# A change to a kernel

A Trainium2 kernel in raw Bass. Each change is traced through the code before it is run; then its result is given, and at the end why.

## The inputs

From the reference program:

~~~python
kernel_name = 'mk_adaln_ffn_d1_seqx_r4_ede8f9'
_drawn_inputs = setup_inputs
def setup_inputs(seed: int=0):
    np.random.seed(seed)
    _w = jnp.asarray
    def _rec_inputs():
        import jax
        import jax.numpy as jnp
        _rk = jax.random.key(seed)
        x = -0.000125 + 0.9999 * jax.random.normal(jax.random.fold_in(_rk, 1), (32, 256, 256), jnp.float32)
        _lenS = 256 - jax.random.randint(jax.random.fold_in(_rk, 7), (32,), 0, max(1, 256 // 4) + 1, jnp.int32)
        _lenS2 = 256 - jax.random.randint(jax.random.fold_in(_rk, 8), (32,), 0, max(1, 256 // 4) + 1, jnp.int32)
        cond_1024 = 0.00513981 + 1.0024 * jax.random.normal(jax.random.fold_in(_rk, 11), (32, 256), jnp.float32)
        return (x, cond_1024)
    x, cond_1024 = _rec_inputs()
    def _L0_cond_setup():
        import jax, jax.numpy as jnp
        import numpy as np
        IN_FEATURES = 256
        OUT_FEATURES = 256
        BATCH = 32
        SEQ = 256
        EPS = 1e-08
        key = jax.random.key(seed)
        k1, k2, k3 = jax.random.split(key, 3)
        Efou = jax.random.normal(k1, (BATCH, SEQ, IN_FEATURES), dtype=jnp.float32)
        y = jax.random.normal(k2, (BATCH, IN_FEATURES), dtype=jnp.float32)
        weight = jax.random.normal(k3, (IN_FEATURES, OUT_FEATURES), dtype=jnp.float32)
        return {'Efou': Efou, 'y': y, 'weight': weight}
    _L0_cond_all = _L0_cond_setup()
    _L0_cond_in = {k: v for k, v in _L0_cond_all.items() if k in ('weight',)}
    del _L0_cond_all
    def _L0_ffn_setup():
        import jax, jax.numpy as jnp
        import numpy as np
        B, S, D = (4, 512, 256)
        EXP = 4
        H = EXP * D
        E = 8
        TOP_K = 2
        key = jax.random.key(seed)
        ks = jax.random.split(key, 8)
        scale1 = 1.0 / np.sqrt(D)
        scale2 = 1.0 / np.sqrt(H)
        x = jax.random.normal(ks[0], (B, S, D), dtype=jnp.float32)
        W1 = jax.random.uniform(ks[1], (E, D, H), jnp.float32, -scale1, scale1)
        b1 = jax.random.uniform(ks[2], (E, H), jnp.float32, -scale1, scale1)
        W2 = jax.random.uniform(ks[3], (E, H, D), jnp.float32, -scale2, scale2)
        b2 = jax.random.uniform(ks[4], (E, D), jnp.float32, -scale2, scale2)
        Wr = jax.random.uniform(ks[5], (D, E), jnp.float32, -scale1, scale1)
        br = jax.random.uniform(ks[6], (E,), jnp.float32, -scale1, scale1)
        return {'input_emb': x, 'W1': W1, 'b1': b1, 'W2': W2, 'b2': b2, 'Wr': Wr, 'br': br}
    _L0_ffn_all = _L0_ffn_setup()
    _L0_ffn_in = {k: v for k, v in _L0_ffn_all.items() if k in ('W1', 'b1', 'W2', 'b2', 'Wr', 'br')}
    del _L0_ffn_all
    return {'x': x, 'cond_1024': cond_1024, 'L0_cond_weight': _L0_cond_in['weight'], 'L0_ffn_W1': _L0_ffn_in['W1'], 'L0_ffn_b1': _L0_ffn_in['b1'], 'L0_ffn_W2': _L0_ffn_in['W2'], 'L0_ffn_b2': _L0_ffn_in['b2'], 'L0_ffn_Wr': _L0_ffn_in['Wr'], 'L0_ffn_br': _L0_ffn_in['br']}
def setup_inputs(seed=0):
    import zlib
    import numpy as np
    out = dict(_drawn_inputs(seed))
    spreads = {}
    factors = {'L0_ffn_b1': 5.447, 'L0_ffn_b2': 4.419}
    for name, (base, spread) in spreads.items():
        noise = np.random.default_rng([zlib.crc32(name.encode()), seed]).standard_normal(out[name].shape)
        drawn = base * np.exp(spread * noise) if base else spread * noise
        out[name] = jnp.asarray(drawn.astype(out[name].dtype))
    for name, factor in factors.items():
        out[name] = (out[name] * factor).astype(out[name].dtype)
    return out
~~~

## The kernel

This version passes the check below. Parts that the changes do not touch are left out, as marked.

~~~python
import concourse.bass as bass
from concourse import mybir
from contextlib import ExitStack
def bass_adaln_moe_ffn(
    nc: bass.Bass,
    x: bass.AP,
    xT: bass.AP,
    condT: bass.AP,
    w: bass.AP,
    wT: bass.AP,
    wr: bass.AP,
    br: bass.AP,
# ... lines 13 to 17 left out
):
# ... lines 19 to 26 left out
    P = 128
    T, D = x.shape
    DC = D // P
    B = condT.shape[2]
    S = T // B
    ST = S // P
# ... lines 33 to 40 left out
    Q = (out.shape[0] - T) // P
    TB = Q * P
    UNITS = TOPK * T // P
    QB = 2
    TBT = QB * P
    NA = -(-(UNITS - 2 * E) // Q)
    LEFT = UNITS + E - 1 - Q * NA
    MAXB = NA + (LEFT + E) // QB
    NSC = Q * NA + QB * (MAXB - NA)
    MOVED = (Q - QB) * NA
    N_SPARE = -(-(NSC + Q) // Q)
    NHALF = -(-LEFT // QB)
    NJ = -(-T // TB)
    ZW = D + E
    EPS = 1e-8
    LAG = 2
    LAG_WIDE = 3
    NHP = 3
    NHX = 4
    HP = 2
    U = 8
# ... lines 62 to 67 stand in the diff
    D_PIECES = (0, 4, 8, 16, 24, 32)
    GT = U * ST
    NG = NT // GT
    HT = NT // 2
    N_PICK = 17
    FAR = -3.0e38
    NOWHERE = 1024.0
    JW = 2 * E * 2
    TG = P // JW
    NTG = NT // TG
    HG = NTG // 2
    BG = 512 // P
    NSEG = 3 * E
    NJ1 = T // 2 // TB
    N1 = -(-(TOPK * T // 2 - E * (TB - 1)) // TB)
    NSC1 = N1 * Q
    NB_MIN = NA + -(-(UNITS - Q * NA) // QB)
    ACT_HI = (3, 6, 7)
# ... lines 86 to 88 left out
    LATE_DVE = tuple(g for g in range(HG, NTG) if g not in LATE_ACT)
    HB = B // 2
# ... lines 91 to 94 left out
    AT_COLUMN = HB + 12
    INIT = 8
    z_rows = nc.dram_tensor("z_rows", (T + TB, ZW), f32, kind="Internal").ap()
    d_rows = nc.dram_tensor("d_rows", (B, ZW), f32, kind="Internal").ap()
    ctx = ExitStack()
    with ctx:
        def sb(name, shape, dt, stack=ctx):
            return stack.enter_context(nc.sbuf_tensor(name, shape, dt))
        def sem(name):
            return ctx.enter_context(nc.semaphore(name))
# ... lines 105 to 117 left out
        ident_r = sb("ident_r", [P, P], f32r)
# ... lines 119 to 127 left out
        early_row_hot = [sb(f"early_row_hot{g}", [P, TG, TOPK, P], bf16, early) for g in range(HG)]
# ... lines 129 to 133 left out
        cond_sb = sb("cond_sb", [P, DC, B], f32)
        ys = sb("ys", [P, DC, B], f32)
        ys2 = sb("ys2", [P, DC, B], f32)
        wr_sb = sb("wr_sb", [P, DC, E], f32)
        v = sb("v", [P, DC, B], f32)
        root = sb("root", [P, DC, B], f32)
        tables = sb("tables", [P, 1], f32)
        rough = sb("rough", [P, DC, B], f32)
        fix = sb("fix", [P, DC, B], f32)
        dT = sb("dT", [P, DC, B], f32)
# ... lines 144 to 155 left out
        before = sb("before", [P, P], bf16)
# ... lines 157 to 213 left out
        d_sb = sb("d_sb", [B, ZW], f32, stage_a)
# ... lines 215 to 226 left out
        h = [sb(f"h{i}", [P, TB], f32, stage_b) for i in range(NHP)]
        h_hi = [sb(f"h_hi{i}", [P, TB], f32r, stage_b) for i in range(NHX)]
        h_lo = [sb(f"h_lo{i}", [P, TB], f32r, stage_b) for i in range(NHX)]
        z_hi = sb("z_hi", [P, DC, TB], f32r, stage_b)
        z_lo = sb("z_lo", [P, DC, TB], f32r, stage_b)
        y = [sb("y0", [P, Q, D], f32, stage_b), y_other]
        b2_r = sb("b2_r", [P, Q, D], f32, stage_b)
        row_hot = [sb(f"row_hot{g}", [P, TG, TOPK, P], bf16, stage_b) for g in range(HG)]
# ... lines 235 to 239 left out
        col_hot_early = sb("col_hot_early", [P, HG, NSC1], bf16, stage_b)
# ... lines 241 to 247 left out
        psum = ctx.enter_context(nc.psum_tensor("psum", [P, 8, 512], f32))
        bank = [psum[:, i, :] for i in range(8)]
        d_ps, dr_ps = bank[0], bank[1]
        m_ps = [bank[2 + c] for c in range(DC)]
        m_late_ps = [bank[3][:, 0:HB * E], bank[2][:, 0:HB * E]]
        z_ps = [psum[:, (4 + ST * u) % 8:(4 + ST * u) % 8 + ST, 0:ZW] for u in range(NZ)]
        def z_at(b):
            return z_ps[b % NZ if b < HB else (b + 1) % 2]
        side = bank[2]
        rank_ps = side[:, 0:E * HT].rearrange("p (e n) -> p e n", e=E)
        total_ps = side[:, E * HT:2 * E * HT].rearrange("p (e n) -> p e n", e=E)
        col_ps, table_ps = side[:, 0:NTG], side[:, NTG:NTG + NSC]
        pick_ps = bank[3].rearrange("p (k n e) -> p k n e", k=4, e=E)
        prefer_ps, bias_ps, tie_ps, rest_ps = [pick_ps[:, k] for k in range(4)]
        rank_sum_ps = bank[3][:, 0:HT * E].rearrange("p (n e) -> p n e", e=E)
        over_ps = bank[3][:, HT * E:HT * E + 2 * TOPK * HT].rearrange("p (a k n) -> p a k n", a=2, k=TOPK)
        row_ps = bank[3][:, HT * E + 2 * TOPK * HT:HT * E + 3 * TOPK * HT].rearrange("p (k n) -> p k n", k=TOPK)
        ahead_ps = total_ps.bitcast(i32)
        n_rows = HT * E + 3 * TOPK * HT
        count_ps, full_ps = bank[3][:, n_rows:n_rows + E], bank[3][:, n_rows + E:n_rows + 2 * E]
        def part_at(g):
            if g == HG - 1:
                return bank[3][:, 0:P]
            into = [bank[0], bank[1], side, side][g // BG]
            return into[:, (g % BG) * P:(g % BG + 1) * P]
        def parts_before(g):
            if g == HG - 1:
                return HG
            return min((g // BG + 1) * BG, HG - 1) if g < HG else (g // BG + 1) * BG
        h_ps = [bank[i] for i in range(HPT)]
        y_ps = [bank[NHP + q] for q in range(Q)]
        zt_ps = [bank[NHP + Q + c] for c in range(DC)]
        s_in_cond = sem("s_in_cond")
        s_in_w = sem("s_in_w")
        s_in_wT = sem("s_in_wT")
        s_in_wr = sem("s_in_wr")
        s_bias = sem("s_bias")
        s_const = sem("s_const")
        s_ys = sem("s_ys")
        s_sum = sem("s_sum")
        s_v = sem("s_v")
        s_root = sem("s_root")
        s_tables = sem("s_tables")
        s_d = sem("s_d")
        s_dr = sem("s_dr")
        s_m = sem("s_m")
        s_drow = sem("s_drow")
        s_dst = sem("s_dst")
        s_drep = [sem(f"s_drep{g}") for g in range(len(D_PIECES) - 1)]
        s_w = sem("s_w")
        s_x = [sem(f"s_x{g}") for g in range(NXS)]
        s_xs = sem("s_xs")
        s_xhi = sem("s_xhi")
        s_xlo = sem("s_xlo")
# ... lines 302 to 329 left out
        s_expert_bias = sem("s_expert_bias")
        s_part = sem("s_part")
        s_psb = sem("s_psb")
        s_tab = sem("s_tab")
        s_dec = sem("s_dec")
        s_early = sem("s_early")
        s_blocks = sem("s_blocks")
        s_idx_early = sem("s_idx_early")
        s_idx = sem("s_idx")
        s_raw = [sem(f"s_raw{k}") for k in range(NQ)]
        s_whi = sem("s_whi")
        s_wlo = sem("s_wlo")
        s_idxg = sem("s_idxg")
        s_idxp = sem("s_idxp")
        s_get = sem("s_get")
        s_first = [sem(f"s_first{q}") for q in range(Q)]
        s_hhi_act = sem("s_hhi_act")
        s_put = sem("s_put")
# ... lines 348 to 353 stand in the diff
        s_h1 = sem("s_h1")
        s_relu = sem("s_relu")
        s_hhi = sem("s_hhi")
        s_hlo = sem("s_hlo")
        s_h2 = sem("s_h2")
        s_rows_done = sem("s_rows_done")
        s_low_sum = sem("s_low_sum")
        s_idx_last = sem("s_idx_last")
        s_y_last = sem("s_y_last")
        s_y = sem("s_y")
        N_CONST = 20
        N_FOLD = 2
        N_BIAS = 2
        N_EARLY = 2
        N_BLOCKS = 5
        def back(c, n=NHP):
            return n if c >= n else c + 1 + (HC - 1 - c) % n
        def tiles_of(b, tail):
# ... lines 372 to 377 left out
        def row_hot_at(g):
            if g < HG:
# ... lines 380 to 383 left out
        def row_of(b):
            return z_row[b % 2] if is_early(b) else z_row[0]
        def y_at(b):
            return y[b % 2] if isinstance(b, int) and b < N1 - 1 else y[0]
        def rows_here(eng, b, tail=False):
            if tail:
                eng.wait_ge(s_get, b * (16 * QB) + 16 * (QB + MOVED - QB))
            elif isinstance(b, int) and b == 0:
                for q in range(Q):
                    eng.wait_ge(s_first[q], 16)
# ... lines 394 to 405 left out
        def expert_of(eng, b):
            if is_early(b):
                eng.wait_ge(s_early, N_EARLY)
                return eng.value_load(early_expert[0:1, b:b + 1], min_val=0, max_val=E - 1)
            if isinstance(b, int):
                eng.wait_ge(s_blocks, N_BLOCKS)
            return eng.value_load(block_expert[0:1, ds(b, 1)], min_val=0, max_val=E - 1)
# ... lines 413 to 418 left out
        def _(sp):
            sp.dma_start(w_sb[:], w.rearrange("(c p) o -> p c o", p=P)).then_inc(s_in_w, 16)
            sp.dma_start(cond_sb[:], condT).then_inc(s_in_cond, 16)
            def load_x(j):
                if j >= NXS:
                    sp.wait_ge(s_xs, (j - NXS + 1) * XG * DC)
                sp.dma_start(x_slot(j), xT[:, :, j * XG * S:(j + 1) * XG * S]).then_inc(s_x[j % NXS], 16)
            load_x(0)
            sp.dma_start(wT_sb[:], wT.rearrange("(c p) i -> p c i", p=P)).then_inc(s_in_wT, 16)
            sp.dma_start(wr_sb[:], wr.rearrange("(c p) e -> p c e", p=P)).then_inc(s_in_wr, 16)
            for j in range(1, NXS):
                load_x(j)
            def store_z(g):
                sp.wait_ge(s_pick, (g + 1) * N_PICK)
                sp.dma_start(z_rows[ds(g * GT * P, GT * P), :].rearrange("(n p) z -> p n z", p=P),
                             z_of_group[g]).then_inc(s_zst[g], 16)
            def load_weights(e, k):
                sp.dma_start(raw[k][:], experts[e, k]).then_inc(s_raw[k], 16)
            sp.dma_start(br_rep[:], br.rearrange("(a e) -> a e", a=1).to_broadcast([P, E])).then_inc(s_bias, 16)
            sp.dma_start(weight_j[:], slot_weight).then_inc(s_bias, 16)
            sp.wait_ge(s_drow, 2)
            sp.dma_start(d_rows, d_sb[:]).then_inc(s_dst, 16)
            sp.wait_ge(s_dst, 16)
            def load_d(i):
                first, end = D_PIECES[i:i + 2]
                if first >= 2 * U:
                    sp.wait_ge(s_z, first - U)
                u = first % (2 * U)
                sp.dma_start(d_rep[:, u // U, u % U:u % U + end - first].rearrange("p b z -> p (b z)"),
# ... lines 448 to 452 left out
            load_d(2)
            load_x(7)
            load_x(8)
            load_x(9)
            load_d(3)
            load_x(10)
            load_x(11)
            load_x(12)
            load_x(13)
            load_d(4)
            store_z(0)
            load_x(14)
            load_x(15)
            store_z(1)
            load_weights(0, 0)
            sp.dma_start(b1_all[:], b1).then_inc(s_expert_bias, 16)
            sp.dma_start(b2_all[:].rearrange("p e d -> p (e d)"),
                         b2.rearrange("(a e) d -> a (e d)", a=1).to_broadcast([P, E * D])).then_inc(s_expert_bias, 16)
# ... lines 471 to 476 stand in the diff
                sp.dma_start(z_rows[T + q * P:T + (q + 1) * P, :], zero[:]).then_inc(s_spare, 16)
            sp.wait_ge(s_early, N_EARLY)
            for g in range(1, NSEG):
                if g == E + 1:
                    sp.wait_ge(s_blocks, N_BLOCKS)
                b = sp.value_load(blocks_to[0:1, g - 1:g], min_val=0, max_val=MAXB)
                for k in range(NQ):
                    sp.wait_ge(s_raw[k], g * 16)
                    sp.wait_ge(s_wlo, b * NQ + k + 1)
                    load_weights(g % E, k)
            for k in range(2):
                sp.wait_ge(s_init[k], INIT // 2 * 16)
            for k in range(NQ):
                sp.wait_ge(s_raw[k], NSEG * 16)
        @block.gpsimd
        def _(pool):
            exact = dict(allow_small_or_imprecise_dtypes=True)
            pool.memset(ident[:], 0.0).then_inc(s_const, 1)
# ... lines 495 to 510 left out
            pool.iota(steps[:], pattern=[[TB, NJ]], base=0, channel_multiplier=0, **exact).then_inc(s_const, 1)
# ... lines 512 to 518 left out
            pool.tensor_copy(ident_r[:], ident[:]).then_inc(s_const, 1)
# ... lines 520 to 522 left out
            def x_lo_of(b):
                pool.wait_ge(s_xhi, b + 1)
                pool.tensor_tensor(out=x_lo[b % NX][:], in0=x_s[b % NS][:], in1=x_hi[b % NX][:].bitcast(f32),
                                   op=ALU.subtract).then_inc(s_xlo, 1)
# ... lines 527 to 549 left out
            for b in range(HB, B):
                folded_weights(b)
            def fetch(b, index, rows):
                for q in range(Q):
                    pool.indirect_dma_start(
                        out=row_of(b)[:, q, :], out_offset=None, in_=rows,
                        in_offset=bass.IndirectOffsetOnAxis(ap=index[:, b * Q + q:b * Q + q + 1], axis=0)
                    ).then_inc(s_get if b else s_first[q], 16)
# ... lines 558 to 569 left out
            def row_free(b):
                pool.wait_ge(s_zt, b + 1)
# ... lines 572 to 643 left out
        def _(act):
            act.wait_ge(s_const, 8)
            act.activation(tables[:], zero[:, 0:1], ACT.Sqrt).then_inc(s_tables, 1)
            def x_s_of(b):
                j = b // XG
                if b % XG == 0:
                    act.wait_ge(s_x[j % NXS], (j // NXS + 1) * 16)
                for c in range(DC):
                    act.activation(x_s[b % NS][:, c, :], x_slot(j)[:, c, (b % XG) * S:(b % XG + 1) * S],
                                   ACT.Copy, scale=ys[:, c, b:b + 1]).then_inc(s_xs, 1)
            def x_hi_of(b):
                act.wait_ge(s_xs, (b + 1) * DC)
                act.activation(x_hi[b % NX][:], x_s[b % NS][:], ACT.Copy).then_inc(s_xhi, 1)
            act.wait_ge(s_ys, 1)
            def z_copy(b):
# ... lines 659 to 662 left out
                act.activation(z_of_group[g][:, u * ST:(u + 1) * ST, :], z_at(b), ACT.Copy).then_inc(s_zcopy, 1)
# ... lines 664 to 666 left out
            x_s_of(0)
            act.wait_ge(s_v, 1)
            act.activation(root[:], v[:], ACT.Sqrt).then_inc(s_root, 1)
            for b in range(HB):
                if b >= NS:
                    act.wait_ge(s_xlo, b - NS + 1)
                if b >= 1:
                    x_s_of(b)
# ... lines 675 to 682 left out
            def aways(n, r, g, half):
                if half == 0 and n >= 1:
                    act.wait_ge(s_rowhot2, n)
                for t in range(half * TG // 2, (half + 1) * TG // 2):
                    for k in range(TOPK):
                        act.activation(away[:, t, k, :], iota_row[:], ACT.Abs,
                                       bias=neg_row[:, k, (g - r * HG) * TG + t:(g - r * HG) * TG + t + 1]
                                       ).then_inc(s_away, 1)
            def row_hot_of(n):
                act.wait_ge(s_part, HG)
# ... lines 693 to 695 left out
            def hot_scaled(r, k):
                act.wait_ge(s_hot, 2 * (r + 1))
                act.activation(hot[:, k, :, 1], hot[:, k, :, 0], ACT.Copy, scale=row_no[:, 0:1]).then_inc(s_hot2, 1)
            def partial_of(g):
                act.wait_ge(s_part, parts_before(g))
                act.activation(partial[:, g * P:(g + 1) * P], part_at(g),
                               ACT.Copy, scale=weight_j[:, g:g + 1]).then_inc(s_psb, 1)
            def col_of_of(r, o, a):
                act.wait_ge(s_column, 2 * r + o + 1)
                tiles = slice(0, NT if r else HT)
                act.activation(col_of[:, tiles, a, :, o], by_tile(column[o][:, :, tiles]), ACT.Copy,
                               bias=float(o)).then_inc(s_colof, 1)
            def weights_hi(b, k, seg, fresh):
# ... lines 709 to 711 left out
                act.activation(w_hi[k][:], raw[k][:], ACT.Copy).then_inc(s_whi, 1)
            def z_hi_of(b, fresh, width=TB):
                act.wait_ge(s_zt, b + 1)
                if not fresh:
                    act.wait_ge(s_h1, b * HC)
                for c in range(DC):
                    act.activation(z_hi[:, c, 0:width], zt_ps[c][:, 0:width], ACT.Copy).then_inc(s_zhi, 1)
# ... lines 719 to 721 left out
            def second_half(b, c):
# ... lines 723 to 755 left out
                if b in (8, 9) and c == 4:
                    for g in range(BG):
                        partial_of(HG + (b - 8) * BG + g)
                if b == 9 and c in (6, 7):
                    col_of_of(1, 0, c - 6)
                if b == 10 and c in (3, 4):
                    col_of_of(1, 1, c - 3)
            def block_of_act(b, fresh, tail=False, final=False):
                wide = tail or is_early(b)
                width, n_h = (TBT, HPT) if tail else (TB, HP)
                e = expert_of(act, b)
# ... lines 767 to 769 left out
                for c in range(HC):
                    act.wait_ge(s_h1, b * HC + c + 1)
                    if not (fresh and c < NHP):
# ... lines 773 to 777 left out
                    act.activation(h[c % NHP][:, 0:width], h_ps[c % n_h][:, 0:width], ACT.Relu,
# ... lines 779 to 783 left out
                    if c == (2 if tail else 1):
                        act.wait_ge(s_rcur, b + 1)
                        for q in range(QB if tail else Q):
                            act.activation(b2_r[:, q, :], b2_all[:, ds(e, 1), :].rearrange("p a d -> p (a d)"),
                                           ACT.Copy, scale=r_cur[:, q:q + 1]).then_inc(s_b2r, 1)
                    if c == 2 and not tail:
                        weights_hi(b, 3, seg, fresh)
                    if c == (5 if wide else 4) and not final:
                        weights_hi(b + 1, 0, seg_next, False)
                    if c == 5 and not wide:
                        weights_hi(b + 1, 1, seg_next, False)
                    if is_early(b):
                        second_half(b, c)
                if final:
                    return
                z_hi_of(b + 1, False, width)
                if wide:
                    weights_hi(b + 1, 1, seg_next, False)
            for b in range(HB, HB + NS - 1):
                act.wait_ge(s_zps, b - NS + 1)
                x_s_of(b)
            for b in range(HB, B - NZ):
                z_copy(b)
                if b in AT_SCALED:
                    hot_scaled(0, AT_SCALED.index(b))
# ... lines 809 to 825 stand in the diff
            z_copy(B - 3)
# ... lines 827 to 833 stand in the diff
            with act.Fori(N1, NA) as b:
                block_of_act(b, False)
            last = last_of(act)
            with act.Fori(NA, last) as b:
                block_of_act(b, False, True)
            block_of_act(last, False, True, True)
        @block.vector
        def _(dve):
            done = {}
            def step(ins, s):
                done[s.name] = done.get(s.name, 0) + 1
                ins.then_inc(s, 1)
                dve.wait_ge(s, done[s.name])
            dve.wait_ge(s_in_cond, 16)
            step(dve.tensor_scalar(ys[:], cond_sb[:], float(D) ** -0.5, None, ALU.mult), s_ys)
            dve.tensor_tensor(out=ys2[:], in0=ys[:], in1=ys[:], op=ALU.mult).then_inc(s_ys, 1)
            dve.wait_ge(s_in_w, 16)
            dve.tensor_tensor(out=w2_sb[:], in0=w_sb[:], in1=w_sb[:], op=ALU.mult).then_inc(s_ys, 1)
            def w_m_lo(u):
                for c in range(DC):
                    dve.tensor_tensor(out=w_m[u][:, 1, c, 0:D], in0=w_sb[:, c, :],
                                      in1=w_m[u][:, 0, c, 0:D].bitcast(f32), op=ALU.subtract).then_inc(s_w, 1)
# ... lines 856 to 861 left out
            step(dve.tensor_scalar(v[:], d_ps[:, 0:DC * B].rearrange("p (c b) -> p c b", c=DC), EPS, None, ALU.add), s_v)
# ... lines 863 to 877 left out
            for c in range(DC):
                dve.tensor_copy(d_sb[:, c * P:(c + 1) * P], dr_ps[0:B, c * P:(c + 1) * P]).then_inc(s_drow, 1)
# ... lines 880 to 883 left out
            for c in range(DC):
                dve.tensor_tensor(out=m_all[:, 1, c, :], in0=m_ps[c][:, 0:HB * E],
                                  in1=m_all[:, 0, c, :].bitcast(f32), op=ALU.subtract).then_inc(s_w, 1)
# ... lines 887 to 896 left out
            def z_of(b):
# ... lines 898 to 901 left out
                dve.tensor_tensor(out=z_of_group[g][:, u * ST:(u + 1) * ST, :], in0=z_at(b),
                                  in1=d_rep[:, g % 2, u:u + 1, :].to_broadcast([P, ST, ZW]), op=ALU.mult).then_inc(s_z, 1)
            def pick_step(n, g):
# ... lines 905 to 919 left out
                if n == 1:
                    dve.wait_ge(s_z, min(g + 1, 2) * U)
                    if g == 2:
                        dve.wait_ge(s_zcopy, B - HB)
# ... lines 924 to 932 left out
                if n == 3:
                    ins = dve.tensor_tensor(out=logit_g, in0=rest, in1=over_e(top), op=ALU.subtract)
# ... lines 935 to 977 left out
            def position(n, r):
# ... lines 979 to 988 left out
                if n == 2:
                    signal(dve.tensor_tensor(out=ahead[:] if r else ahead_ps, in0=incl[r][:], in1=total_ps,
                                             op=ALU.subtract), s_place)
# ... lines 992 to 1007 left out
                if n == 9:
                    dve.scalar_tensor_tensor(out=neg_row[:], in0=over[:, 0], scalar=float(P), in1=place[:],
                                             op0=ALU.mult, op1=ALU.subtract).then_inc(s_negrow, 1)
                    signal(dve.scalar_tensor_tensor(out=row[:] if r else row_ps, in0=over[:, 0], scalar=-float(P),
                                                    in1=place[:], op0=ALU.mult, op1=ALU.add), s_place)
                if n in (10, 11):
                    if r:
                        dve.wait_ge(s_part, HG)
# ... lines 1016 to 1022 left out
            def row_hot_of(r, g):
                if r:
                    dve.wait_ge(s_part, HG)
                t = (g - r * HG) * TG
# ... lines 1027 to 1030 left out
            def full_blocks(n):
                if n == 1:
                    signal(dve.tensor_copy(count_ps, incl[0][:, :, HT - 1]), s_block)
                    return
                last(s_block)
                if n == 2:
                    signal(dve.tensor_tensor(out=more[:, :, 0:NJ1], in0=by_expert(count_ps, NJ1),
                                             in1=steps[:, 1:NJ1 + 1].unsqueeze(1).to_broadcast([P, E, NJ1]), op=ALU.is_ge), s_block)
                if n == 3:
                    signal(dve.tensor_reduce(full_ps, more[:, :, 0:NJ1], AX.X, ALU.add), s_block)
                if n == 4:
                    signal(dve.tensor_tensor_scan(ends[:, 0:E], ones[:, 0:E], full_ps, 0.0, ALU.mult, ALU.add), s_block)
                    dve.tensor_scalar(full_q[:], full_ps, float(Q), None, ALU.mult).then_inc(s_dec, 1)
                if n == 5:
                    signal(dve.tensor_tensor(out=full_from[:], in0=ends[:, 0:E], in1=full_ps, op=ALU.subtract), s_block)
                    signal(dve.tensor_copy(full_e[:], full_ps), s_block)
            def early_tables():
                last(s_block)
                signal(dve.tensor_tensor(out=past[:], in0=blocks[:, 0:N1].unsqueeze(2).to_broadcast([P, N1, E]),
                                         in1=ends[:, 0:E].unsqueeze(1).to_broadcast([P, N1, E]), op=ALU.is_ge), s_block)
# ... lines 1051 to 1056 stand in the diff
                dve.tensor_copy(early_expert[:], ended[:, 0:N1]).then_inc(s_early, 1)
            def first_column(r):
                tiles = slice(0, NT if r else HT)
                n = NT if r else HT
                last(s_block)
                last(s_place)
                signal(dve.scalar_tensor_tensor(out=at_first[:, :, tiles], in0=by_expert(full_from[:], n), scalar=float(Q),
                                                in1=col_i[:, :, tiles], op0=ALU.mult, op1=ALU.add), s_block)
            def beyond(r, o):
                tiles = slice(0, NT if r else HT)
                n = NT if r else HT
                if r:
                    dve.wait_ge(s_colof, 4)
                dve.wait_ge(s_dec, 1)
                signal(dve.scalar_tensor_tensor(out=column[o][:, :, tiles], in0=col_i[:, :, tiles], scalar=float(o),
                                                in1=by_expert(full_q[:], n), op0=ALU.add, op1=ALU.is_ge), s_block)
            def early_column(o):
                last(s_block)
                dve.scalar_tensor_tensor(out=column[o][:, :, 0:HT], in0=column[o][:, :, 0:HT], scalar=NOWHERE,
# ... lines 1076 to 1107 left out
                row_hot_of(0, n - 1)
                full_blocks(n)
            row_hot_of(0, 5)
            row_hot_of(0, 6)
            first_column(0)
            beyond(0, 0)
            beyond(0, 1)
            early_column(0)
            early_column(1)
            dve.wait_ge(s_column, 2)
            dve.tensor_scalar(col_of[:, 0:HT, :, :, 1], by_tile(column[1][:, :, 0:HT]).unsqueeze(2).to_broadcast([P, HT, 2, E]),
                              1.0, None, ALU.add).then_inc(s_colof, 2)
            row_hot_of(0, 7)
            dve.wait_ge(s_colps, 1)
            step(dve.tensor_copy(col_j[:, 0:HG], col_ps[:, 0:HG]), s_colj)
            dve.tensor_tensor(out=col_hot_early[:], in0=iota_col[:, 0:NSC1].unsqueeze(1).to_broadcast([P, HG, NSC1]),
                              in1=col_j[:, 0:HG].unsqueeze(2).to_broadcast([P, HG, NSC1]),
                              op=ALU.is_equal).then_inc(s_colhot, 1)
# ... lines 1126 to 1131 stand in the diff
                if n == 18:
                    position(1, 1)
                if n == 19:
                    position(2, 1)
                if n == 20:
                    position(3, 1)
                if n == 21:
                    position(4, 1)
                if n == 22:
                    position(5, 1)
                if n == 23:
                    position(6, 1)
                if n == 24:
                    position(7, 1)
                if n == 25:
                    position(8, 1)
                if n == 26:
                    position(9, 1)
# ... lines 1150 to 1166 left out
                if n == 36:
                    last(s_block)
                    dve.tensor_tensor(out=late_e[:], in0=nb_e[:], in1=full_e[:], op=ALU.subtract).then_inc(s_block, 1)
                    signal(dve.scalar_tensor_tensor(out=left[:], in0=nb_e[:], scalar=-float(TB), in1=count_e[:],
# ... lines 1171 to 1180 left out
                if n == 37:
                    last(s_block)
                    dve.tensor_tensor_scan(given_to[:], ones[:, 0:E], give[:], 0.0, ALU.mult, ALU.add).then_inc(s_block, 1)
                    signal(dve.tensor_tensor(out=late_e[:], in0=late_e[:], in1=give[:], op=ALU.subtract), s_block)
# ... lines 1185 to 1201 left out
                if n == 39:
                    last(s_block)
                    signal(dve.tensor_tensor(out=late_e[:], in0=ends[:, E:2 * E], in1=ends[:, E - 1:2 * E - 1],
                                             op=ALU.subtract), s_block)
# ... lines 1206 to 1209 left out
                    dve.tensor_tensor(out=jump[:], in0=ends[:, E - 1:2 * E - 1], in1=ends[:, 0:E],
                                      op=ALU.subtract).then_inc(s_block, 1)
                    signal(dve.scalar_tensor_tensor(out=left[:], in0=late_e[:], scalar=-float(TB), in1=count_e[:],
# ... lines 1213 to 1218 left out
                if n == 40:
# ... lines 1220 to 1229 left out
                    signal(dve.scalar_tensor_tensor(out=begin[:], in0=ends[:, 2 * E - 1:NSEG - 1], scalar=float(QB), in1=whole_q[:],
                                                    op0=ALU.mult, op1=ALU.subtract), s_block)
# ... lines 1232 to 1235 left out
                    signal(dve.scalar_tensor_tensor(out=jump_tail[:], in0=jump_tail[:], scalar=float(MOVED), in1=jump[:],
                                                    op0=ALU.add, op1=ALU.subtract), s_block)
# ... lines 1238 to 1285 left out
            def weights_lo(b, k):
                dve.wait_ge(s_whi, b * NQ + k + 1)
                dve.tensor_tensor(out=w_lo[k][:], in0=raw[k][:], in1=w_hi[k][:].bitcast(f32),
                                  op=ALU.subtract).then_inc(s_wlo, 1)
            def z_lo_of(b, width=TB):
                for c in range(DC):
                    dve.wait_ge(s_zhi, b * DC + c + 1)
                    dve.tensor_tensor(out=z_lo[:, c, 0:width], in0=zt_ps[c][:, 0:width], in1=z_hi[:, c, 0:width].bitcast(f32),
                                      op=ALU.subtract).then_inc(s_zlo, 1)
            def take_weights(b, fresh, tail=False):
                tiles = QB if tail else Q
                e = expert_of(dve, b)
# ... lines 1298 to 1300 left out
                dve.tensor_copy(r_next[:, 0:tiles],
                                row_of(b)[:, 0:tiles, ds(e + D, 1)].rearrange("p q a -> p (q a)")).then_inc(s_rnext, 1)
# ... lines 1303 to 1336 left out
            def block_of_dve(b, fresh, tail=False, final=False):
                width = TBT if tail else TB
# ... lines 1339 to 1347 left out
                for c in range(HC):
# ... lines 1349 to 1355 left out
                    else:
                        dve.tensor_copy(h_hi[i][:, 0:width], h[c % NHP][:, 0:width]).then_inc(s_hhi, 1 + given)
                        given = 0
                        dve.wait_ge(s_hhi, b * HC + c + 1)
                    dve.tensor_tensor(out=h_lo[i][:, 0:width], in0=h[c % NHP][:, 0:width], in1=h_hi[i][:, 0:width].bitcast(f32),
                                      op=ALU.subtract).then_inc(s_hlo, 1)
                    if c == (0 if tail else 1):
                        weights_lo(b, 2)
                    if c == (2 if tail else 3):
                        weights_lo(b, 3)
                    if c == (4 if fresh else 3) and not final:
                        take_weights(b + 1, False, tail)
                    if c == (6 if wide else 4) and not final:
                        weights_lo(b + 1, 0)
                    if c == 5 and not wide:
                        weights_lo(b + 1, 1)
                    if is_early(b):
                        for t in TURN.get(c, ()):
                            second_half(b * 5 + t)
                if final:
                    return
# ... lines 1377 to 1386 stand in the diff
                block_of_dve(b, False)
            block_of_dve(NA, False, True)
            last_block = last_of(dve)
            with dve.Fori(NA + 1, last_block) as b:
                block_of_dve(b, False, True)
            block_of_dve(last_block, False, True, True)
            y_of(last_block, s_y_last, True)
            dve.wait_ge(s_put, last_block * (16 * QB) + 16 * (Q + MOVED + QB))
            dve.tensor_copy(r_cur[:], r_next[:]).then_inc(s_rcur, 1)
        @block.tensor
        def _(pe):
            pe.wait_ge(s_ys, 3)
            for oc in range(DC):
                for c in range(DC):
                    ins = pe.matmul(d_ps[:, oc * B:(oc + 1) * B], w2_sb[:, c, oc * P:(oc + 1) * P], ys2[:, c, :],
                                    start=(c == 0), stop=(c == DC - 1))
            ins.then_inc(s_sum, 1)
            pe.wait_ge(s_const, N_CONST)
            pe.wait_ge(s_d, 5)
            for c in range(DC):
                ins = pe.transpose(dr_ps[0:B, c * P:(c + 1) * P], dT[:, c, :], ident[:])
# ... lines 1408 to 1417 left out
            def project_plain(b, tiles=range(ST)):
                if 0 in tiles:
                    pe.wait_ge(s_xs, (b + 1) * DC)
                    pe.wait_ge(s_wf, (b - HB + 1) * N_FOLD)
                    if b < HB + 2:
                        pe.wait_ge(s_z, (b - HB) * 2 + HB - 2)
                    else:
                        pe.wait_ge(s_zcopy, b - HB - 1)
                for j in tiles:
                    for c in range(DC):
                        ins = pe.matmul(z_at(b)[:, j, :], x_s[b % NS][:, c, j * P:(j + 1) * P], w_f[b % NW][:, c, :],
                                        start=(c == 0), stop=(c == DC - 1))
                if ST - 1 in tiles:
                    ins.then_inc(s_zps, 1)
            def project(b):
# ... lines 1433 to 1438 left out
                for j in range(ST):
# ... lines 1440 to 1458 left out
            def parts(r, g):
                if g in LATE_ACT:
                    pe.wait_ge(s_rowhot2, LATE_ACT.index(g) + 1)
                else:
                    pe.wait_ge(s_rowhot, (tuple(range(HG)) + LATE_DVE).index(g) + 1)
                rows = row_hot_at(g)
                if g >= HG + BG:
                    pe.wait_ge(s_psb, HG + BG)
                for t in range(TG):
                    for k in range(TOPK):
                        ins = pe.matmul(part_at(g)[t * JW:(t + 1) * JW, :],
                                        hot[:, k, (g - r * HG) * TG + t].rearrange("p s e o -> p (s e o)"),
                                        rows[:, t, k, :], start=(k == 0), stop=(k == TOPK - 1))
                ins.then_inc(s_part, 1)
            def columns(r):
                pe.wait_ge(s_colof, 4 * (r + 1))
                for g in range(NTG if r else HG):
                    ins = pe.matmul(col_ps[:, g:g + 1],
                                    col_of[:, g * TG:(g + 1) * TG].rearrange("p t s e o -> p (t s e o)"),
                                    ident_bf[:, 0:1], start=True, stop=True)
                ins.then_inc(s_colps, 1)
            def table(r):
                groups, width = (NTG, NSC) if r else (HG, NSC1)
                pe.wait_ge(s_colhot, 1 + 4 * r)
                for g in range(groups):
                    pe.wait_ge(s_psb, g + 1)
                    ins = pe.matmul(table_ps[:, 0:width], partial[:, g * P:(g + 1) * P], (col_hot if r else col_hot_early)[:, g, :],
                                    start=(g == 0), stop=(g == groups - 1))
                ins.then_inc(s_tab, 1)
            for b in range(HB, B - NZ):
                project_plain(b)
                if b == AT_RANK:
                    ranks(0)
                if b == AT_PARTS:
                    pe.wait_ge(s_hot2, TOPK)
                    for g in range(BG):
                        parts(0, g)
# ... lines 1496 to 1508 stand in the diff
                if (b, c) == (7, 6):
                    pe.wait_ge(s_hot2, 2 * TOPK)
                    for g in range(HG, HG + BG):
                        parts(1, g)
                if (b, c) == (8, 6):
                    for g in range(HG + BG, NTG):
                        parts(1, g)
                if (b, c) == (10, 6):
                    pe.wait_ge(s_psb, NTG)
                    columns(1)
                if (b, c) == (11, 7):
                    table(1)
            def transpose_tile(b, q, c):
                return pe.transpose(zt_ps[c][:, q * P:(q + 1) * P].bitcast(f32r),
                                    row_of(b)[:, q, c * P:(c + 1) * P].bitcast(f32r), ident_r[:])
            def transpose_z(b, tail=False):
                rows_here(pe, b, tail)
                for c in range(DC):
                    for q in range(QB if tail else Q):
                        ins = transpose_tile(b, q, c)
                ins.then_inc(s_zt, 1)
# ... lines 1530 to 1535 left out
            def first_product(b, c, fresh, tail):
                width, n_h = (TBT, HPT) if tail else (TB, HP)
# ... lines 1538 to 1542 left out
                for dc in range(DC):
                    if c == 0:
                        pe.wait_ge(s_zlo, b * DC + dc + 1)
                    pe.matmul(hp, w1(w_hi, c, dc), z_hi[:, dc, 0:width], start=(dc == 0), stop=False)
                    pe.matmul(hp, w1(w_hi, c, dc), z_lo[:, dc, 0:width], start=False, stop=False)
                    ins = pe.matmul(hp, w1(w_lo, c, dc), z_hi[:, dc, 0:width], start=False, stop=(dc == DC - 1))
# ... lines 1549 to 1564 left out
            def second_product(b, c, fresh, tail):
                tiles = QB if tail else Q
                pe.wait_ge(s_hlo, b * HC + c + 1)
                if c == 0 and fresh:
                    pe.wait_ge(s_zcopy, B - HB)
# ... lines 1570 to 1582 left out
                            ins.then_inc(s_h2, 1)
                        elif c == HC - 1:
                            ins.then_inc(s_rows_done, 1)
            def block_of_pe(b, fresh, tail=False, final=False):
                lag = LAG_WIDE if tail or is_early(b) else LAG
                for c in range(HC):
                    if c == (4 if fresh else 4 if tail else 2) and not final:
                        transpose_z(b + 1, tail)
                    first_product(b, c, fresh, tail)
                    if c >= lag:
                        second_product(b, c - lag, fresh, tail)
                    if is_early(b):
                        second_half(b, c)
                if final:
                    last_products(b, lag)
                    return
                for c in range(HC - lag, HC):
                    second_product(b, c, fresh, tail)
# ... lines 1601 to 1612 stand in the diff
                block_of_pe(b, False)
            last = last_of(pe)
            with pe.Fori(NA, last) as b:
                block_of_pe(b, False, True)
            block_of_pe(last, False, True, True)
def kernel(**inputs):
    import numpy as _np
    import concourse.bacc as _bacc
    from concourse import mybir as _mybir
    from concourse.bass_utils import run_bass_kernel_spmd as _run
    P = 128
    Q = 3
    a = {k: _np.asarray(v) for k, v in inputs.items()}
    x = a["x"]
    B, S, D = x.shape
    w = a["L0_cond_weight"]
    W1, W2 = a["L0_ffn_W1"], a["L0_ffn_W2"]
    E, _, H = W1.shape
    HC, DC, NQ = H // P, D // P, 4
    q1 = W1.reshape(E, DC, P, NQ, H // NQ).transpose(0, 3, 2, 1, 4).reshape(E, NQ, P, -1)
    q2 = W2.reshape(E, NQ, HC // NQ, P, D).transpose(0, 1, 3, 2, 4).reshape(E, NQ, P, -1)
    arrays = {
        "x": x.reshape(B * S, D),
        "xT": x.reshape(B * S, DC, P).transpose(2, 1, 0),
        "condT": a["cond_1024"].reshape(B, DC, P).transpose(2, 1, 0),
# ... lines 1638 to 1645 left out
    NT = B * S // P
# ... lines 1647 to 1654 left out
    out = nc.dram_tensor("out", (B * S + Q * P, D), _mybir.dt.from_np(x.dtype), kind="ExternalOutput").ap()
    bass_adaln_moe_ffn(nc, *args, out)
    r = _run(nc, [arrays], core_ids=[0])
    return r.results[0]["out"][:B * S].reshape(B, S, D)
~~~

## The check

Each version is built for the chip and then run in the instruction-level simulator with its race detector on. The run must end, and the outputs must be finite and agree with the reference within bounds. A version can fail by a data race, a semaphore race, a deadlock, NaN or inf, wrong values, a read of memory that it has not written, or a refusal by the build. The simulator fills memory that was never written with NaN and refuses most reads of bytes that still belong to an earlier tile.

## Change 1, to the kernel above

~~~diff
--- before.py
+++ after.py
@@ -62,6 +62,7 @@
     XG = 2
     NS = 4
     NX = 4
+    FIRST_ROWS = (Q - 1) * P
     NZ = 3
     NW = 4
     NXS = 6
@@ -348,6 +349,9 @@
         s_zt = sem("s_zt")
         s_zhi = sem("s_zhi")
         s_zlo = sem("s_zlo")
+        s_zt_part = sem("s_zt_part")
+        s_zhi_part = sem("s_zhi_part")
+        s_zlo_part = sem("s_zlo_part")
         s_rnext = sem("s_rnext")
         s_rcur = sem("s_rcur")
         s_b2r = sem("s_b2r")
@@ -471,6 +475,7 @@
             sp.wait_ge(s_wf, HB * N_FOLD)
             load_weights(0, 1)
             sp.wait_ge(s_xs, B * DC)
+            sp.wait_ge(s_first[1], 16)
             for k in range(2, NQ):
                 load_weights(0, k)
             for q in range(Q):
@@ -809,17 +814,18 @@
                 if b == AT_PARTS:
                     for g in range(BG):
                         partial_of(g)
+                if b == AT_COLUMN:
+                    break
                 act.wait_ge(s_zps, b)
                 x_s_of(b + NS - 1)
                 if b == HB:
                     exps(1)
-                if b == AT_COLUMN:
-                    for a in range(2):
-                        col_of_of(0, 0, a)
+            for a in range(2):
+                col_of_of(0, 0, a)
             for g in range(BG, HG):
                 partial_of(g)
-            act.wait_ge(s_part, HG)
-            expert_of(act, 0)
+            x_s_of(B - 1)
+            act.wait_ge(s_early, N_EARLY)
             seg_first = segment_of(act, 0)
             weights_hi(0, 0, seg_first, True)
             weights_hi(0, 1, seg_first, True)
@@ -827,7 +833,13 @@
             z_copy(B - 2)
             act.wait_ge(s_bias, N_BIAS * 16)
             act.wait_ge(s_expert_bias, 2 * 16)
-            z_hi_of(0, True)
+            act.wait_ge(s_zt_part, 1)
+            for c in range(DC):
+                act.activation(z_hi[:, c, 0:FIRST_ROWS], zt_ps[c][:, 0:FIRST_ROWS], ACT.Copy).then_inc(s_zhi_part, 1)
+            act.wait_ge(s_zt, 1)
+            for c in range(DC):
+                act.wait_ge(s_zlo_part, c + 1)
+                act.activation(z_hi[:, c, FIRST_ROWS:TB], zt_ps[c][:, FIRST_ROWS:TB], ACT.Copy).then_inc(s_zhi, 1)
             z_copy(B - 1)
             for b in range(N1):
                 block_of_act(b, b == 0)
@@ -1051,6 +1063,7 @@
                 dve.tensor_copy(blocks_to[:, 0:E], ends[:, 0:E]).then_inc(s_early, 1)
                 last(s_block)
                 signal(dve.tensor_reduce(ended[:, 0:N1], past[:], AX.X, ALU.add), s_block)
+            def early_experts():
                 for k in range(NQ):
                     dve.memset(began[:, k:k + 1], 0.0).then_inc(s_wlo, 1)
                 last(s_block)
@@ -1126,6 +1139,7 @@
             early_tables()
             dve.wait_ge(s_tab, 1)
             dve.tensor_scalar(idx_early[:], table_ps[:, 0:NSC1], -1.0, None, ALU.add).then_inc(s_idx_early, 1)
+            early_experts()
             def second_half(n):
                 if n <= N_PICK:
                     pick_step(n, 2)
@@ -1377,10 +1391,18 @@
                 z_lo_of(b + 1, width)
                 if wide:
                     weights_lo(b + 1, 1)
+            dve.wait_ge(s_first[0], 16)
             weights_lo(0, 0)
             weights_lo(0, 1)
+            for c in range(DC):
+                dve.wait_ge(s_zhi_part, c + 1)
+                dve.tensor_tensor(out=z_lo[:, c, 0:FIRST_ROWS], in0=zt_ps[c][:, 0:FIRST_ROWS],
+                                  in1=z_hi[:, c, 0:FIRST_ROWS].bitcast(f32), op=ALU.subtract).then_inc(s_zlo_part, 1)
+            for c in range(DC):
+                dve.wait_ge(s_zhi, c + 1)
+                dve.tensor_tensor(out=z_lo[:, c, FIRST_ROWS:TB], in0=zt_ps[c][:, FIRST_ROWS:TB],
+                                  in1=z_hi[:, c, FIRST_ROWS:TB].bitcast(f32), op=ALU.subtract).then_inc(s_zlo, 1)
             take_weights(0, True)
-            z_lo_of(0)
             for b in range(N1):
                 block_of_dve(b, b == 0)
             with dve.Fori(N1, NA) as b:
@@ -1496,13 +1518,13 @@
                 if b == AT_MORE_PARTS:
                     for g in range(BG, HG - 1):
                         parts(0, g)
-            project_plain(B - 3, range(1))
+            project_plain(B - 3)
             columns(0)
             parts(0, HG - 1)
             table(0)
-            project_plain(B - 3, range(1, ST))
-            pe.wait_ge(s_whi, 2)
-            project_plain(B - 2)
+            project_plain(B - 2, range(1))
+            pe.wait_ge(s_whi, 1)
+            project_plain(B - 2, range(1, ST))
             def second_half(b, c):
                 if (b, c) == (3, 1):
                     ranks(1)
@@ -1601,12 +1623,16 @@
             pe.wait_ge(s_first[0], 16)
             project_plain(B - 1, range(1))
             pe.wait_ge(s_zcopy, B - HB - 1)
-            for q in range(Q):
+            for q in range(Q - 1):
                 pe.wait_ge(s_first[q], 16)
                 for c in range(DC):
                     ins = transpose_tile(0, q, c)
+            ins.then_inc(s_zt_part, 1)
+            project_plain(B - 1, range(1, ST))
+            pe.wait_ge(s_first[Q - 1], 16)
+            for c in range(DC):
+                ins = transpose_tile(0, Q - 1, c)
             ins.then_inc(s_zt, 1)
-            project_plain(B - 1, range(1, ST))
             for b in range(N1):
                 block_of_pe(b, b == 0)
             with pe.Fori(N1, NA) as b:
~~~

### Trace

1. Hunks in order.
- Constant `FIRST_ROWS = (3-1)*128 = 256`; TB = 384.
- New semaphores `s_zt_part`, `s_zhi_part`, `s_zlo_part`.
- SP: waits `s_first[1] >= 16` before `load_weights(0, 2)`, `(0, 3)`.
- ACT loop: breaks at b = AT_COLUMN = 28; `col_of_of(0,0,a)` follows the loop; `x_s_of(31)` moves behind `partial_of(4..7)`; `wait_ge(s_part, HG)` and `expert_of` give way to `wait_ge(s_early, 2)`.
- ACT: `z_hi_of(0, True)` split into columns 0:256 and 256:384 of `zt_ps[c]`.
- DVE: `early_experts()` split from `early_tables()`, called after `idx_early`.
- DVE: waits `s_first[0]`; `z_lo_of(0)` split in two, placed before `take_weights(0, True)`.
- PE: `project_plain(29)` whole; `project_plain(30)` split around `s_whi >= 1`.
- PE: transposes of block 0 split, q = 0,1 then q = 2, with tile 1 of `project_plain(31)` between.

2. Banks. NHP = 3 and Q = 3 give `y_ps` = banks 3,4,5 and `zt_ps` = banks 6, 7. With ST = 2: `z_ps[0]` = banks 4,5, `z_ps[1]` = banks 6,7. For b >= 16, `z_at(b) = z_ps[(b+1)%2]`: 29 → banks 4,5; 30 → banks 6,7; 31 → banks 4,5.

3. The break. The loop runs b = 16..28. The last trip does `z_copy(28)` and now skips `wait_ge(s_zps, 28)` and `x_s_of(31)`. `x_s_of(31)` writes `x_s[3]`, last read by PE in `project_plain(27)`. Is the dropped wait needed? `z_copy(28)` reads `z_at(28)` and must follow `s_zps >= 29`; its wait lies in lines 659 to 662, left out. A printed line closes it anyway: `partial_of(7)` waits `s_part >= parts_before(7) = 8`, and `parts(0, 7)` follows `project_plain(29)` on PE, where matmuls complete in program order. The same wait replaces the removed `wait_ge(s_part, HG)`.

4. Cycle from the moved work? `project_plain(29)` needs `s_xs >= 60` (`x_s_of(29)`, trip 26) and `s_zcopy >= 12` (`z_copy(27)`), both met inside the loop. `columns(0)` needs `s_colof >= 4`: two from ACT after the loop, two from DVE. `table(0)` needs `s_psb` up to 8, from `partial_of(4..7)`. `project_plain(30)` needs `s_xs >= 62` (trip 27) and `s_zcopy >= 13` (trip 28). `s_whi >= 1` comes from `weights_hi(0,0)`, after `s_early >= 2`; `early_experts()` comes after `s_tab >= 1`, given by `table(0)` before that PE wait. No cycle. `project_plain(31)` needs `s_xs >= 64`, from `x_s_of(31)`, and `s_zcopy >= 14`, from `z_copy(29)`.

5. SP wait on `s_first[1]`. The gathers of block 0 need `idx_early`, from `table(0)`, which needs nothing SP issues later. The zero rows of `z_rows[T:]` now follow those gathers; which rows `fetch(0, ...)` is given is left out. `weights_hi(0,2)` and `(0,3)` arise inside block 0, so the delay blocks nothing earlier.

6. `early_experts()`. The `s_early` increments keep their order, `blocks_to` then `early_expert`, and every printed wait is for 2. The four `s_wlo` memsets still precede `weights_lo(0,0)`. `last(s_block)` still stands before the copy from `ended`.

7. First writes into banks 6,7. `pe.wait_ge(s_zcopy, B - HB - 1)` = 15 means `z_copy(30)` has finished reading them. Closed. Transposes q = 0,1 write columns 0:256 of bank 6 and bank 7, all 128 partitions; `s_zt_part` goes to 1 on the last.

8. ACT, first part. After `z_copy(B - 2)` and `wait_ge(s_zt_part, 1)` it reads `zt_ps[0][:, 0:256]`, then `zt_ps[1][:, 0:256]`. DVE waits `s_zhi_part >= c+1` and reads `zt_ps[c][:, 0:256]`. For c = 0 DVE is on bank 6 while ACT is on bank 7; for c = 1 ACT has finished. ACT against DVE is clean here.

9. PE, second part. After `s_zt_part` the PE stream is: `project_plain(B - 1, range(1, ST))` (no waits, since 0 is not in `tiles`; writes bank 5), `pe.wait_ge(s_first[Q - 1], 16)`, then `transpose_tile(0, 2, c)` into `zt_ps[c][:, 256:384]`, banks 6 and 7. Is that write ordered against the reads of step 8? PE waits only on a gather DMA. It waits on neither `s_zhi_part` nor `s_zlo_part`. ACT's first-part reads wait on `s_zt_part`; DVE's on `s_zhi_part`, `s_first[0]` and `s_whi`. These hunks print the stretch without gaps, so no hidden line orders them. The columns are disjoint, but the bank and all four quadrants are shared. The Trainium skill, "PSUM — Partial Sum Buffer", states that a TensorE write and a ScalarE or VectorE read on one bank and quadrant collide even at disjoint columns, and that guarding goes by bank, not by address. Before the change, all six transposes preceded `s_zt` and ACT read only after it. The overlap is close in time too: two matmuls separate `s_zt_part` from the q = 2 transposes once the third gather has landed. This is an unordered pair on banks 6 and 7.

10. Second part, ACT against DVE. ACT waits `s_zt >= 1` and `s_zlo_part >= c+1` before reading bank 6+c, so DVE's first-part read of that bank is done. DVE's second read waits `s_zhi >= c+1`. At c = 0, ACT reads bank 6 while DVE may read bank 7; these are different banks. This guarding by bank is exactly what the PE side of step 9 lacks.

11. Counts. `s_zhi` and `s_zlo` still gain DC = 2 for block 0 and `s_zt` gains 1. `first_product(0,0)` waits `s_zlo >= dc+1`; DVE's first-part write of `z_lo[:, dc]` precedes that increment on its FIFO queue, and `z_hi` first part was awaited through `s_zhi_part`. All columns 0:384 of `z_hi`, `z_lo` are written before PE reads them. `row_free(0)` waits `s_zt >= 1`, after all six transposes in PE order.

12. `z_copy(31)` reads banks 4,5 after `project_plain(31)` has incremented `s_zps`, now earlier than `s_zt`. `take_weights(0, True)` moves later; its readers come in block 0. Nothing new there. SBUF does not grow.

13. Weighing. No cycle, count mismatch or unwritten read was found. The one fault in printed lines is step 9: the q = 2 transposes write banks 6 and 7 with no order against ACT's and DVE's reads of columns 0:256 of the same banks. The doubt is whether the check treats disjoint columns of one bank as conflicting; the hardware rule does. The forecast is a data race by PSUM bank conflict.

Verdict before the run: it fails with a data race (chance of passing: 35 in 100).

### Result

The version failed with a data race.

~~~text
PsumBankConflict: PSUM bank conflict (core 0): PE WRITE(psum) and the earlier Activation READ(psum) both use PSUM bank 6, partitions 0-31, and nothing orders them: the earlier instruction is Activation instruction #114 and engine PE is only synchronized with Activation instructions through #113.
Prior Instruction I-1746 : ACT Activation wait:S[s_zt_part]>=1 out=[dt.float32r@z_hi_set:[[768, 128], [1, 256]]] in=[dt.float32@psum_set+3072:[[4096, 128], [1, 256]], 0, 1, 0] func=ActivationFunctionType.Copy  update:S[s_zhi_part]++1
Current Instruction I-6907 :  PE Matmult wait:S[s_first2]>=16 out=[dt.float32r@psum_set+3328:[[4096, 128], [1, 128]]] in=[dt.float32r@ident_r_set:[[128, 128], [1, 128]], dt.float32r@z_row0_set+528:[[792, 128], [1, 128]]] start_tensor_calc=True stop_tensor_calc=True is_transpose=True tile_size=(128, 128) tile_position=(0, 0) 
~~~

## Trying a fix

Step 9 found this fault. PE's I-6907, waiting only on `s_first2` >= 16, writes bank 6 at byte 3328, column 256 - 192 = 64 words past 3072; Activation's I-1746 reads 256 columns from 3072. Step 9's bank rule applies: each third transpose needs both first-part readers finished, so `s_zlo_part` must reach `c + 1`.

~~~diff
--- before.py
+++ after.py
@@ -1632,4 +1632,5 @@
             pe.wait_ge(s_first[Q - 1], 16)
             for c in range(DC):
+                pe.wait_ge(s_zlo_part, c + 1)
                 ins = transpose_tile(0, Q - 1, c)
             ins.then_inc(s_zt, 1)
~~~

DVE's increment of `s_zlo_part` follows its own read of `zt_ps[c]` and, through `s_zhi_part`, Activation's read, so one wait per bank orders PE after both. Those reads need `s_zt_part`, the weights and the first gather, all available before the new wait, so no cycle appears. The second increment stays ordered after the first. What remains is a later fault hidden behind the stop, likely only in left-out lines. Chance of passing: 85 in 100.

The patched version passed the check.

The passing run confirms that a per-bank `s_zlo_part` wait orders PE behind both readers and makes no deadlock; the patched version was not run on a chip. It cures the fault and gives up the overlap of the q = 2 transposes with first-part reads on their own bank. The try's "at byte 3328, column 256 - 192 = 64 words past 3072" is false: offsets count fp32 elements, so that write starts at column 256.

## Why change 1 failed

PSUM is guarded by bank and quadrant, not by address, as the Trainium skill, "PSUM — Partial Sum Buffer", states. In the original kernel all six transposes preceded `s_zt`, and `z_hi_of` waited on it before reading. A chip would be harmed whenever the accesses overlap in time: that page reports a collision error even at disjoint columns, and mostly wrong read data (not run).

The trace in hindsight. Step 9 decided it. One phrase of step 5 says too much: "now follow those gathers" is not ensured for the q = 2 gather, since SP waits on `s_first[1]`; this has no bearing on the failure. The result settles the doubt of step 13: the check treats disjoint columns of one bank as conflicting. The bank 7 and DVE pairs of step 9 follow from the code and were not reported; the patched version orders them too, through the wait for `c + 1`. Steps 3 and 5 touched left-out lines and said so. Step 4's "No cycle" passed over the `s_wf` wait in `project_plain`, whose increments are not printed. Step 5's "needs nothing SP issues later" also rested partly on unprinted waits. Both runs got past these points without a deadlock.

To carry over. When a PSUM result is split so that ScalarE or VectorE starts reading one part early, check which bank and quadrant the remaining TensorE writes land in. Disjoint columns do not separate them; they need another bank, other quadrants, or a semaphore that orders them with the readers.
